# A change to a kernel

A Trainium2 kernel in raw Bass. Each change is traced through the code before it is run; then its result is given, and at the end why.

## The inputs

From the reference program:

~~~python
kernel_name = 'mk_decoder_postln_d1_seqx_r8_27a9ef'
~~~

The reference program's inputs, by name, type and shape:

~~~text
x: float32 [32, 128, 128]
ctx_1024: float32 [32, 128, 128]
L0_attn_W_in: float32 [512, 128]
L0_attn_conv_w: float32 [256, 1, 4]
L0_attn_conv_b: float32 [256]
L0_attn_W_x: float32 [96, 256]
L0_attn_W_dt: float32 [256, 64]
L0_attn_b_dt: float32 [256]
L0_attn_A_log: float32 [256, 16]
L0_attn_D_skip: float32 [256]
L0_attn_W_out: float32 [128, 256]
L0_xattn_W_Q: float32 [128, 128]
L0_xattn_W_K: float32 [128, 128]
L0_xattn_W_V: float32 [128, 128]
L0_xattn_W_O: float32 [128, 128]
L0_ffn_w_red: float32 [128, 16]
L0_ffn_wg: float32 [8, 16]
L0_ffn_w1: float32 [8, 128, 512]
L0_ffn_b1: float32 [8, 512]
L0_ffn_w2: float32 [8, 512, 128]
L0_ffn_b2: float32 [8, 128]
~~~

## The kernel

This version passes the check below. Parts that the changes do not touch are left out, as marked.

~~~python
from contextlib import ExitStack
import numpy as np
import concourse.bass as bass
from concourse import mybir
ALU = mybir.AluOpType
ACT = mybir.ActivationFunctionType
AX = mybir.AxisListType
F32 = mybir.dt.float32
BF16 = mybir.dt.bfloat16
I32 = mybir.dt.int32
U32 = mybir.dt.uint32
P = 128
NSEQ = 32
UB = 4
UN = NSEQ // UB
UT = UB * P
H, DH = 8, 16
HV = H // 2
EI, NST, RANK = 256, 16, 64
NE, FF = 8, 512
FC = FF // P
TOK = NSEQ * P
CAP = 2 * TOK
# ... lines 24 to 29 left out
EPS = 1e-5
def at_least(eng, sem, n):
    if isinstance(n, int) and n <= 0:
        return
    eng.wait_ge(sem, n)
class Chain:
    def __init__(self, eng, sem):
        self.eng, self.sem, self.done, self.n = eng, sem, 0, 0
    def __call__(self, ins):
        self.n += 1
        ins.then_inc(self.sem, 1)
        self.eng.wait_ge(self.sem, self.done + self.n)
    def enter(self, rounds, per_round):
        self.before, self.per_round = self.done + self.n, per_round
        self.done, self.n = self.before + rounds * per_round, 0
    def leave(self, rounds):
        assert self.n == self.per_round, f"a round has {self.n} steps"
        self.done, self.n = self.before + rounds * self.per_round, 0
def decoder_program(nc, x_t, x_tok, ctx_t, wz_t, wx_t, wx_rows, wdt_t, small, a_log, wout_t, wqkvo_t,
                    wred_t, wg, w1b, w2, b2, consts, out):
    ctx = ExitStack()
    with ctx:
        def sb(name, shape, dt=F32):
            return ctx.enter_context(nc.sbuf_tensor(name, shape, dt))
        def sem(name):
            return ctx.enter_context(nc.semaphore(name))
        lists = nc.dram_tensor("expert_lists", [(NE + 1) * CAP, ROW], F32, kind="Internal").ap()
        bias_parts = nc.dram_tensor("bias_parts", [3, NE * P], BF16, kind="Internal").ap()
        ps = ctx.enter_context(nc.psum_tensor("ps", [P, 8, 512], F32))
        W0, W1, W2, CT = ps[:, 4, :], ps[:, 5, :], ps[:, 6, :], ps[:, 7, :]
        wz = sb("wz", [P, EI]); wx = sb("wx", [P, 2, 2 * NST]); wxr = sb("wxr", [RANK, EI]); wdt = sb("wdt", [RANK, EI])
        sm = sb("sm", [P, 4])
# ... lines 62 to 69 left out
        rank = cst[:, o:o + UB * NE]; o += UB * NE
# ... lines 71 to 74 left out
        ones_b = sb("ones_b", [P, P], BF16); before = sb("before", [P, P], BF16)
# ... lines 76 to 79 left out
        v = sb("v", [P, 14, 2]); dn = sb("dn", [P, 3, 2 * NST])
        STEPS = 7
        rpow = sb("rpow", [P, STEPS, 2 * NST])
# ... lines 83 to 93 stand in the diff
        VW = H * (2 * DH + DH)
        vbd = sb("vbd", [P, 2, UB, VW])
        mx = sb("mx", [P, 2, P]); E = sb("E", [P, 4, H, P])
        xt = E[:, :, :, :].rearrange("p j h q -> p (j h q)").rearrange("p (u t) -> p u t", u=UN)
# ... lines 98 to 106 stand in the diff
        ge = sb("ge", [1, 2, NT * NE]); tab = sb("tab", [1, 2, NT], I32); pad_at = sb("pad_at", [1, NE], I32)
        BW = NE
        bf = sb("bf", [P, 3, BW]); bp = sb("bp", [P, 3, BW], BF16)
# ... lines 110 to 119 left out
        st3 = sb("st3", [P, NX, 6]); mv3 = sb("mv3", [P, 4, NX])
        ve3 = sb("ve3", [P, NX]); rs3 = sb("rs3", [P, NX]); nb3 = sb("nb3", [P, NX])
        S = {n: sem(n) for n in (
# ... lines 123 to 133 stand in the diff
        ck_in = [sem(f"ck_in{u}") for u in range(UN)]
        xk_in = [sem(f"xk_in{p}") for p in range(2)]
        ct_in_s = [sem(f"ctx_in{p}") for p in range(2)]
        rows_out = [sem(f"rows_out{k}") for k in range(2 * UB)]
        rows_in = [sem(f"rows_in{k}") for k in range(NX)]
# ... lines 139 to 145 stand in the diff
        def schedule2(eng, group, chain=None, per_round=0):
            for n in range(5):
                group(n, n // 2, n % 2)
# ... lines 149 to 159 left out
        def _(sp):
            def load(n):
                par, cols = n % 2, bass.ds(n * UT, UT)
                at_least(sp, S["ln1_var"], n - 1)
                sp.dma_start(xk[:, par, :], x_tok[:, cols]).then_inc(xk_in[par], 16)
                at_least(sp, S["v_ready"], n - 1)
                sp.dma_start(ct_in[:, par, :], ctx_t[:, cols]).then_inc(ct_in_s[par], 16)
            def early(n):
                cols = bass.ds(n * UT, UT)
# ... lines 169 to 180 stand in the diff
            early(2)
            early(3)
            load(0)
            early(4)
            early(5)
            sp.dma_start(bf[:, 0, :], b2).then_inc(S["bias_in"], 16)
# ... lines 187 to 189 left out
            sp.wait_ge(S["bias_out"], 1)
            sp.dma_start(bias_parts.rearrange("k (p f) -> p k f", p=P), bp[:, :, :]).then_inc(S["bias_back"], 16)
            sp.wait_ge(S["bias_back"], 16)
            sp.wait_ge(S["memset_done"], 4)
            sp.dma_start(bias[0:3, :], bias_parts).then_inc(S["bias_back"], 16)
# ... lines 195 to 201 stand in the diff
            for e in range(NE // 2):
                at = sp.value_load(pad_at[0:1, e:e + 1], min_val=0, max_val=NE * CAP)
                sp.dma_start(lists[bass.ds(at, P), :], pad[:, :]).then_inc(S["pads_out"], 16)
            sp.wait_ge(S["table_ready"], 1)
            first = sp.value_load(tab[0:1, 0, 0:1], min_val=0, max_val=NE * CAP)
            for n, q in enumerate(rows_out):
                sp.wait_ge(q, 16 * (UN // 2 + n // UB))
            sp.wait_ge(S["pads_out"], 16 * NE)
            def group(n, k, par):
                if isinstance(n, int) and n >= NG:
                    return
                for s in range(GT):
# ... lines 214 to 221 left out
                    sp.dma_start(xr[:, slot, :], lists[bass.ds(at, P), :]).then_inc(rows_in[slot], 16)
                    row = at // CAP * P
                    sp.dma_start(w1t[:, slot, :], w1b[bass.ds(row, P), :]).then_inc(w1_in[slot], 16)
# ... lines 225 to 231 left out
        def _(pe):
            mm, tr = nc.tensor.matmul, nc.tensor.transpose
# ... lines 234 to 243 left out
            def gates(u):
                pe.wait_ge(xt_in[u], 16)
                if u == 0:
                    pe.wait_ge(S["gate_in"], 16)
                at_least(pe, S["z_gated"], u - 1)
                for c in range(2):
                    last = mm(ps[:, 2 * (u % 2) + c, :], wz[:, c * P:(c + 1) * P], xt[:, u, :], start=True, stop=True)
                last.then_inc(S["z_ready"], 1)
            def keys(u):
                pe.wait_ge(ck_in[u], 16)
                if u == 0:
# ... lines 255 to 265 stand in the diff
                if real(u):
                    pe.wait_ge(S["g_ready"], u + 1)
                    if u == 0:
# ... lines 269 to 284 stand in the diff
                    last.then_inc(S["x1T_ready"], 1)
            def queries(u):
                if real(u):
                    pe.wait_ge(S["x1T_copied"], u + 1)
                    at_least(pe, S["ln2_sum"], u - 1)
# ... lines 290 to 292 left out
                    mm(W2, wqkvo[:, 0, :], x1T[:, :], start=True, stop=True).then_inc(S["q_ready"], 1)
# ... lines 294 to 301 left out
            def score(u, j):
                if real(u):
# ... lines 304 to 306 left out
                    if u == 0:
                        pe.wait_ge(S["k_copied"], UN)
                        pe.wait_ge(S["z_gated"], UN)
                    at_least(pe, S["recip_ready"], i - 1)
                    for hh in range(2):
                        half = slice(hh * P // 2, (hh + 1) * P // 2)
# ... lines 313 to 321 left out
            def context(u, j):
                if real(u):
                    pe.wait_ge(S["attn_ready"], UB * u + j + 1)
                    if j == 0:
                        pe.wait_ge(S["v_copied"], u + 1)
                        at_least(pe, S["ctx_copied"], u)
                    for odd in range(2):
                        for pair in range(H // 2):
                            at = (2 * pair + odd) * 2 * DH + pair * 2 * DH
                            last = mm(CT[pair * 2 * DH:(pair + 1) * 2 * DH, j * P:(j + 1) * P],
                                      vbd[:, u % 2, j, at:at + 2 * DH], E[:, j, 2 * pair + odd, :],
                                      start=(odd == 0), stop=(odd == 1))
                    last.then_inc(S["ctx_ready"], 1)
            def project(u):
                if real(u):
                    pe.wait_ge(S["ctx_copied"], u + 1)
                    at_least(pe, S["diff_ready"], u)
                    pe.wait_ge(S["qbd_ready"], min(u + 2, UN))
                    for b in range(UB):
                        last = mm(W2[:, b * P:(b + 1) * P], ctT[:, b, :], wqkvo[:, 3, :],
                                  start=True, stop=True)
                    last.then_inc(S["proj"], 1)
            def turn_x2(u):
# ... lines 345 to 351 stand in the diff
            def route_logits(u):
                if real(u):
                    pe.wait_ge(S["x2T_copied"], u + 1)
                    pe.wait_ge(S["qbd_ready"], min(u + 3, UN))
                    pe.wait_ge(S["ln2_sum"], u + 1)
                    for t in range(UB):
                        last = mm(W2[:, t * NE:(t + 1) * NE], x2T[:, t, :], wr[:, :], start=True, stop=True)
                    last.then_inc(S["logits"], 1)
# ... lines 360 to 369 stand in the diff
                        last = mm(pos[:, t * NE:], ones_b[:, :], oh[:, 0:UB - t, :],
# ... lines 371 to 406 stand in the diff
            pe.wait_ge(S["experts_in"], 16)
            pe.wait_ge(S["bias_back"], 32)
            def turn_rows(t, k, slot):
                pe.wait_ge(rows_in[slot], 16 * (k + 1))
                at_least(pe, S["rowT_copied"], t)
# ... lines 412 to 446 left out
        def _(act):
# ... lines 448 to 461 left out
            for n in range(STEPS):
                A(rpow[:, n, :], dn[:, 1, :], ACT.Exp, scale=-float(2 ** n)).then_inc(S["decay"], 1)
            def gate(u):
                act.wait_ge(S["z_ready"], u + 1)
                A(sz[:, u, :, :], ps[:, 2 * (u % 2):2 * (u % 2) + 2, :], ACT.Silu).then_inc(S["z_gated"], 1)
            def copy_keys(u):
                act.wait_ge(S["k_ready"], u + 1)
                A(kt[:, u, :], ps[:, 5 + 2 * (u % 2), :], ACT.Identity).then_inc(S["k_copied"], 1)
            def exps(u, j):
                if real(u):
                    act.wait_ge(S["shifted"], UB * u + j + 1)
                    A(E[:, j, :, :], E[:, j, :, :], ACT.Exp).then_inc(S["exp_ready"], 1)
            def normed_x1(u):
                if real(u):
                    act.wait_ge(S["ln1_shift"], u + 1)
                    at_least(act, S["x1T_ready"], u)
                    at_least(act, S["x1_kept"], u)
                    for b in range(UB):
                        last = A(x1[:, b, :], xs[:, b, :], ACT.Identity, bias=nb[:, b:b + 1], scale=rs[:, b:b + 1])
                    last.then_inc(S["x1_ready"], 1)
            def keep_x1(u):
                if real(u):
                    act.wait_ge(S["x1_ready"], u + 1)
                    at_least(act, S["ln2_sum"], u - 1)
                    A(x1r[:, u % 2, :, :], x1[:, :, :], ACT.Identity).then_inc(S["x1_kept"], 1)
            def copy_x1T(u):
                if real(u):
                    act.wait_ge(S["x1T_ready"], u + 1)
                    at_least(act, S["q_ready"], u)
                    A(x1T[:, :], W1, ACT.Identity).then_inc(S["x1T_copied"], 1)
            def head_queries(u):
                if real(u):
                    act.wait_ge(S["q_ready"], u + 1)
                    at_least(act, S["scores"], UB * (u - 1))
                    for v_ in range(HV):
                        last = A(qbd[:, u % 2, v_, :, :], W2, ACT.Identity, scale=hmask[:, v_:v_ + 1])
                    last.then_inc(S["qbd_ready"], 1)
            def copy_values(u):
                if real(u):
                    act.wait_ge(S["v_ready"], u + 1)
                    at_least(act, S["ctx_ready"], UB * (u - 1))
                    if u < 2:
                        act.wait_ge(S["vbd_zeroed"], 2)
                    A(vbd[:, u % 2, :, :].rearrange("p b (h w) -> p b h w", w=3 * DH)[:, :, :, 0:DH],
                      W1, ACT.Identity).then_inc(S["v_copied"], 1)
# ... lines 507 to 511 left out
            def normed_x2(u):
                if real(u):
                    act.wait_ge(S["ln2_shift"], u + 1)
                    if u >= 2:
                        for t in range(UB):
                            act.wait_ge(rows_out[u % 2 * UB + t], 16 * ((u + 1) // 2))
                    A(x2[:, u % 2, :, P + 1], ids, ACT.Identity, bias=base[:, u:u + 1])
                    for b in range(UB):
                        last = A(x2[:, u % 2, b, 0:P], xs2[:, b, :], ACT.Identity, bias=nb2[:, b:b + 1],
                                 scale=rs2[:, b:b + 1])
                    last.then_inc(S["x2_ready"], 1)
            def copy_x2T(u):
                if real(u):
                    act.wait_ge(S["x2T_ready"], u + 1)
                    at_least(act, S["logits"], u)
                    A(x2T[:, :, :], W0, ACT.Identity).then_inc(S["x2T_copied"], 1)
            def route_exp(u):
                if real(u):
# ... lines 530 to 552 stand in the diff
                at = act.value_load(pad_at[0:1, e:e + 1], min_val=0, max_val=NE * CAP)
                act.dma_start(lists[bass.ds(at, P), :], pad[:, :]).then_inc(S["pads_out"], 16)
            def copy_rows(t, n, s, slot):
                act.wait_ge(S["rowT"], t + 1)
                if not isinstance(t, int) or t >= GT:
                    at_least(act, S["hidden"], t - GT + 1)
# ... lines 559 to 561 left out
                A(xrT[:, s, :], ps[:, 0, 0:P], ACT.Identity).then_inc(S["rowT_copied"], 1)
# ... lines 563 to 587 left out
        def _(dve):
# ... lines 589 to 597 left out
            V.tensor_copy(pad[:, P:P + 1], pad[:, 0:1]).then_inc(S["pad_ready"], 1)
            dve.wait_ge(S["delta_in"], 32)
            V.tensor_reduce(dlt[:, :], wxr[:, :], AX.X, ALU.add).then_inc(S["dlt_ready"], 1)
            dve.wait_ge(S["router_in"], 32)
            link(V.tensor_tensor(g8[:, 0:16], wgs[:, :], wgs[:, :], ALU.mult))
            V.tensor_reduce(g8[:, 16:17], g8[:, 0:16], AX.X, ALU.add).then_inc(S["router_norm"], 1)
            dve.wait_ge(S["delta_raw"], 1)
            dve.wait_ge(S["skip_in"], 16)
# ... lines 606 to 626 left out
            V.tensor_tensor(dn3[:, 1], dn3[:, 0], delta, ALU.mult).then_inc(S["dax"], 1)
# ... lines 628 to 638 left out
            for c in range(2):
                last = V.tensor_scalar(yd[:, c, :], yd[:, c, :], sm[:, 2 + c:3 + c], None, ALU.add)
            last.then_inc(S["yd_ready"], 1)
            def router():
                dve.wait_ge(S["router_pow"], 1)
                link(V.tensor_scalar(g8[:, 18:19], g8[:, 17:18], 1e-4, None, ALU.max))
# ... lines 645 to 651 stand in the diff
                link(V.tensor_copy(wr[:, :], W2[:, 16:16 + NE]))
                dve.wait_ge(S["bias_in"], 16)
                for n in range(3):
                    link(V.tensor_copy(bp[:, n, :], bf[:, n, :]))
                    if n < 2:
                        link(V.tensor_tensor(bf[:, n + 1, :], bf[:, n, :], bp[:, n, :], ALU.subtract))
                V.tensor_copy(pr[:, 0, :], wr[:, :]).then_inc(S["bias_out"], 1)
            def variance(st, mv, ve, done):
                V.tensor_tensor(mv[:, 1], st[:, :, 1], st[:, :, 4], ALU.subtract)
                link(V.scalar_tensor_tensor(mv[:, 2], st[:, :, 2], P * EPS, st[:, :, 5], ALU.add, ALU.add))
# ... lines 662 to 674 stand in the diff
                    pp = 2 * (j % 2)
                    link(V.tensor_reduce(mx[:, j % 2, :], ps[:, pp:pp + 2, :].rearrange("p g (h q) -> p q (g h)", h=4),
                                         AX.X, ALU.max))
            def shift(u, j):
                if real(u):
                    pp = 2 * (j % 2)
                    at_least(dve, S["ctx_ready"], UB * u + j - 3)
                    V.tensor_tensor(E[:, j, :, :], ps[:, pp:pp + 2, :].rearrange("p g (h q) -> p (g h) q", h=4),
                                    mx[:, j % 2, :].unsqueeze(1).to_broadcast([P, H, P]),
                                    ALU.subtract).then_inc(S["shifted"], 1)
            def inverse(u, j):
                if real(u):
                    i = UB * u + j
                    dve.wait_ge(S["summed"], i + 1)
                    at_least(dve, S["attn_ready"], i - 1)
                    V.reciprocal(re[:, j % 2, :], ps[:, 2 * (j % 2), 0:P]).then_inc(S["recip_ready"], 1)
            def last_weights():
                jj = UB - 1
                dve.wait_ge(S["recip_ready"], UB * UN)
                V.tensor_tensor(E[:, jj, :, :], E[:, jj, :, :],
                                re[:, jj % 2, :].unsqueeze(1).to_broadcast([P, H, P]), ALU.mult)
                dve.wait_ge(S["attn_ready"], UB * UN - 1)
                V.tensor_copy(mx[0:1, 0, 0:1], re[0:1, jj % 2, 0:1]).then_inc(S["attn_ready"], 1)
# ... lines 698 to 706 stand in the diff
            def ln1(u):
                if real(u):
                    dve.wait_ge(S["mixed"], u + 1)
                    dve.wait_ge(xk_in[u % 2], 16 * (u // 2 + 1))
# ... lines 711 to 717 stand in the diff
                    at_least(dve, S["x2_ready"], u)
                    dve.wait_ge(S["x1_kept"], u + 1)
# ... lines 720 to 785 stand in the diff
            link(V.tensor_scalar(cn[0:1, 1, :], rank[0:1, 0:NE], float(-CAP), float(NE * CAP), ALU.mult, ALU.add))
            V.tensor_tensor(pad_at[:, :], cn[0:1, 1, :], cn[0:1, 0, :], ALU.add).then_inc(S["counts"], 1)
            link(V.tensor_scalar(cn[0:1, 3, :], cn[0:1, 0, :], float(P - 1), 1.0 / P, ALU.add, ALU.mult))
            link(V.tensor_scalar(cni[:, :], cn[0:1, 3, :], 1.0 / 256 - 0.5, None, ALU.add))
            link(V.tensor_copy(cn[0:1, 4, :], cni[:, :]))
            link(V.tensor_tensor_scan(cn[0:1, 5, :], cn[0:1, 4, :], cn[0:1, 4, :], 0.0, ALU.add, ALU.bypass))
# ... lines 792 to 802 left out
            V.tensor_scalar(tab[:, 1, :], tb[:, 0, :], float(NE - 1), None, ALU.min).then_inc(S["table_ready"], 1)
            def group(n, k, par):
                whole = isinstance(n, int)
                for s in range(GT):
                    t = n * GT + s
                    if s == 0 and (not whole or n >= 2):
                        dve.wait_ge(S["rstd3"], n - 1)
                        lo, hi = par * GT, par * GT + GT
                        V.tensor_tensor(nb3[:, lo:hi], mv3[:, 0, lo:hi], rs3[:, lo:hi],
                                        ALU.mult).then_inc(S["shift3"], 1)
                    if not whole or 2 <= t < NT + 2:
# ... lines 814 to 817 left out
                        V.scalar_tensor_tensor(rsd[:, slot, :], ps[:, 4 + slot % 2, 0:P], xr[:, slot, P:P + 1],
                                               xr[:, slot, 0:P], ALU.mult, ALU.add).then_inc(S["res_ready"], 1)
                        dve.wait_ge(S["res_ready"], t - 1)
                        link(V.bn_stats(st3[:, slot, :], rsd[:, slot, :]))
                    if s == 1 and (not whole or 1 <= n <= NG):
                        lo = (1 - par) * GT
                        variance(st3[:, lo:lo + GT, :], mv3[:, :, lo:lo + GT], ve3[:, lo:lo + GT], S["var3"])
                        if not whole or n >= 3:
                            for slot in range(lo, lo + GT):
                                dve.wait_ge(final_out[slot], 16 * (k if par == 1 else k - 1))
# ... lines 828 to 830 left out
        def _(pool):
            G = nc.gpsimd
            G.memset(vbd[:, 0, :, :], 0.0).then_inc(S["vbd_zeroed"], 1)
            G.memset(ones3[:, :], 0.0).then_inc(S["memset_done"], 1)
            G.memset(bias[:, :], 0.0).then_inc(S["memset_done"], 1)
            pool.wait_ge(S["memset_done"], 2)
            G.memset(ones3[0:3, :], 1.0).then_inc(S["memset_done"], 1)
            G.iota(tailx[:, :], pattern=[[QR, UB]], base=NE * CAP, channel_multiplier=1).then_inc(S["memset_done"], 1)
            pool.wait_ge(S["router_norm"], 1)
            G.tensor_tensor(g8[:, 17:18], g8[:, 16:17], g8[:, 19:20], ALU.pow).then_inc(S["router_pow"], 1)
            pool.wait_ge(S["pad_ready"], 1)
# ... lines 842 to 845 left out
            def normalize(u, j):
                if real(u) and (u, j) != (UN - 1, UB - 1):
                    pool.wait_ge(S["recip_ready"], UB * u + j + 1)
                    G.tensor_tensor(E[:, j, :, :], E[:, j, :, :],
# ... lines 850 to 895 stand in the diff
                def power():
                    if not whole or 1 <= n <= NG:
                        lo = (1 - par) * GT
# ... lines 899 to 919 left out
            for n, q in enumerate(rows_out):
                pool.wait_ge(q, 16 * (UN // 2 + n // UB))
            pool.wait_ge(S["pads_out"], 16 * NE)
            pool.wait_ge(S["bias_back"], 32)
VECTOR_STEPS_2 = 10
def constants():
# ... lines 926 to 928 left out
    rank = np.tile(NE - np.arange(NE), UB)[None, :].repeat(P, 0).astype(f)
# ... lines 930 to 932 left out
    before = (p[:, None] < p[None, :]).astype(f)
# ... lines 934 to 976 left out
~~~

## The check

Each version is built for the chip and then run in the instruction-level simulator with its race detector on. The run must end, and the outputs must be finite and agree with the reference within bounds. A version can fail by a data race, a semaphore race, a deadlock, NaN or inf, wrong values, a read of memory that it has not written, or a refusal by the build. The simulator fills memory that was never written with NaN and refuses most reads of bytes that still belong to an earlier tile.

## Change 1, to the kernel above

~~~diff
--- before.py
+++ after.py
@@ -83,11 +83,11 @@
         yd = sb("yd", [P, 2, P]); wsum = sb("wsum", [P, 2, P])
         wr = sb("wr", [P, NE]); g8 = sb("g8", [NE, 20]); wgT = sb("wgT", [16, NE])
         xk = sb("xk", [P, 2, UT]); ct_in = sb("ct_in", [P, 2, UT])
-        sz = sb("sz", [P, UN, 2, UT]); g = sb("g", [P, 2, UT])
+        sz = sb("sz", [P, UN, 2, UT])
         w2s = sz[:, 0:UN // 2, :, :].rearrange("p u c t -> p (u c t)")
-        xs = sb("xs", [P, UB, P]); st = sb("st", [P, UB, 6]); mv = sb("mv", [P, 4, UB])
+        xs = sb("xs", [P, UB, P]); st = sb("st", [P, UB, 6]); mv = sb("mv", [P, UB, 2]); nm = sb("nm", [P, UB])
         ve = sb("ve", [P, UB]); rs = sb("rs", [P, UB]); nb = sb("nb", [P, UB])
-        xs2 = sb("xs2", [P, UB, P]); st2 = sb("st2", [P, UB, 6]); mv2 = sb("mv2", [P, 4, UB])
+        xs2 = sb("xs2", [P, UB, P]); st2 = sb("st2", [P, UB, 6]); mv2 = sb("mv2", [P, UB, 2]); nm2 = sb("nm2", [P, UB])
         ve2 = sb("ve2", [P, UB]); rs2 = sb("rs2", [P, UB]); nb2 = sb("nb2", [P, UB])
         x1 = sb("x1", [P, UB, P]); x1r = sb("x1r", [P, 2, UB, P]); x1T = sb("x1T", [P, UT])
         qbd = sb("qbd", [P, 2, HV, UB, P]); kt = sb("kt", [P, UN, UT])
@@ -98,9 +98,9 @@
         ck = qbd[:, :, :, :, :].rearrange("p k h b q -> p (k h b q)").rearrange("p (u t) -> p u t", u=UN)
         re = sb("re", [P, 2, P]); ctT = sb("ctT", [P, UB, P])
         x2 = sb("x2", [P, 2, UB, ROW]); x2T = sb("x2T", [P, UB, P])
-        df = sb("df", [P, UB, NE]); er = sb("er", [P, UB, NE]); rk = sb("rk", [P, UB, NE])
+        df = sb("df", [P, UB, NE]); least = sb("least", [P, UB, NE]); below = sb("below", [P, UB, NE]); er = sb("er", [P, UB, NE]); rk = sb("rk", [P, UB, NE])
         r4 = sb("r4", [P, 6, UB]); oh = sb("oh", [P, UB, NE], BF16)
-        seen = sb("seen", [P, 2, NE], BF16); cu = sb("cu", [P, NE]); pr = sb("pr", [P, UB, NE])
+        base_b = sb("base_b", [P, UB * NE], BF16); seen = sb("seen", [P, 2, NE], BF16); cu = sb("cu", [P, NE]); pr = sb("pr", [P, UB, NE])
         idx = sb("idx", [P, 2, UB], U32)
         pad = sb("pad", [P, ROW]); tailx = sb("tailx", [QR, UB], U32)
         tb = sb("tb", [1, 12, NT]); cn = sb("cn", [P, 8, NE]); cni = sb("cni", [1, NE], I32)
@@ -123,11 +123,11 @@
             "delta_in mix_in skip_in gate_in router_in consts_in weights_in qkvo_in experts_in bias_in bias_out bias_back memset_done vbd_zeroed ones_done mix_rows dlt_ready "
             "delta_pre delta_raw exp_a ln_c a_exp dax decay yd_ready router_norm router_pow wg_turned wgT_ready "
             "router_mm "
-            "z_ready z_gated g_ready mixed ln1_var ln1_rstd ln1_shift x1_ready x1_kept x1T_ready "
+            "z_ready z_gated g_ready mixed ln1_var ln1_eps ln1_rstd ln1_shift x1_ready x1_kept x1T_ready "
             "x1T_copied q_ready qbd_ready k_ready k_copied v_ready v_copied "
             "scores shifted exp_ready summed recip_ready attn_ready ctx_ready ctx_copied "
-            "proj ln2_sum ln2_var ln2_rstd ln2_shift x2_ready x2T_ready x2T_copied logits diff_ready "
-            "gate_exp onehot pos_ready idx_ready pads_out pad_ready counts table_ready "
+            "proj ln2_sum ln2_var ln2_eps ln2_rstd ln2_shift x2_ready x2T_ready x2T_copied logits diff_ready "
+            "gate_exp ranked best below onehot counted pos_ready placed score_ready seen_ready idx_ready pads_out pad_ready counts table_ready "
             "dve act pool rowT rowT_copied hidden gelu y_ready res_ready var3 rstd3 "
             "shift3 out_ready ids_kept").split()}
         xt_in = [sem(f"xt_in{u}") for u in range(UN)]
@@ -139,7 +139,7 @@
         w1_in = [sem(f"w1_in{k}") for k in range(NX)]
         final_out = [sem(f"final_out{k}") for k in range(NX)]
         def schedule(unit):
-            for a in range(-2, UN + 2):
+            for a in range(-2, UN + 3):
                 unit(a)
         def real(u):
             return 0 <= u < UN
@@ -169,12 +169,12 @@
                 sp.dma_start(xt[:, n, :], x_t[:, cols]).then_inc(xt_in[n], 16)
                 sp.dma_start(ck[:, n, :], ctx_t[:, cols]).then_inc(ck_in[n], 16)
             sp.dma_start(wxr[:, :], wx_rows).then_inc(S["delta_in"], 16)
+            sp.dma_start(sm[:, :], small).then_inc(S["skip_in"], 16)
+            sp.dma_start(wz[:, :], wz_t).then_inc(S["gate_in"], 16)
             sp.dma_start(wgs[:, :], wg).then_inc(S["router_in"], 16)
             sp.dma_start(wred[:, :], wred_t).then_inc(S["router_in"], 16)
-            sp.dma_start(sm[:, :], small).then_inc(S["skip_in"], 16)
-            sp.dma_start(wz[:, :], wz_t).then_inc(S["gate_in"], 16)
+            early(0)
             sp.dma_start(wqkvo[:, :, :], wqkvo_t).then_inc(S["qkvo_in"], 16)
-            early(0)
             early(1)
             sp.dma_start(cst[:, :], consts).then_inc(S["consts_in"], 16)
             sp.dma_start(wout[:, :, :], wout_t).then_inc(S["weights_in"], 16)
@@ -195,7 +195,7 @@
             for n in range(2, UN):
                 load(n)
                 if n == UN // 2 + 1:
-                    sp.wait_ge(S["g_ready"], UN // 2)
+                    sp.wait_ge(S["mixed"], UN // 2)
                     sp.dma_start(w2s, w2).then_inc(S["experts_in"], 16)
             sp.wait_ge(S["pad_ready"], 1)
             sp.wait_ge(S["counts"], 2)
@@ -255,11 +255,12 @@
                     pe.wait_ge(S["qkvo_in"], 16)
                 at_least(pe, S["k_copied"], u - 1)
                 mm(ps[:, 5 + 2 * (u % 2), :], wqkvo[:, 1, :], ck[:, u, :], start=True, stop=True).then_inc(S["k_ready"], 1)
-            def router():
+            def router_turn():
                 pe.wait_ge(S["router_norm"], 2)
                 pe.wait_ge(S["consts_in"], 16)
                 pe.wait_ge(S["router_in"], 32)
                 tr(W2[0:16, 0:NE], g8[:, 0:16], ident[0:NE, 0:NE]).then_inc(S["wg_turned"], 1)
+            def router_product():
                 pe.wait_ge(S["wgT_ready"], 1)
                 mm(W2[:, 16:16 + NE], wred[:, :], wgT[:, :], start=True, stop=True).then_inc(S["router_mm"], 1)
             def mix(u):
@@ -269,16 +270,17 @@
                         pe.wait_ge(S["weights_in"], 16)
                     at_least(pe, S["ln1_var"], u)
                     at_least(pe, S["x2T_copied"], u - 3)
+                    at_least(pe, S["placed"], u - 3)
                     for b in range(UB):
                         for c in range(2):
-                            last = mm(W0[:, b * P:(b + 1) * P], g[:, c, b * P:(b + 1) * P], wout[:, c, :],
+                            last = mm(W0[:, b * P:(b + 1) * P], sz[:, u, c, b * P:(b + 1) * P], wout[:, c, :],
                                       start=(c == 0), stop=(c == 1))
                     last.then_inc(S["mixed"], 1)
             def turn_x1(u):
                 if real(u):
                     pe.wait_ge(S["x1_ready"], u + 1)
                     if u == 0:
-                        pe.wait_ge(S["k_copied"], UN)
+                        pe.wait_ge(S["k_copied"], UN - 1)
                     at_least(pe, S["v_copied"], u)
                     for b in range(UB):
                         last = tr(W1[:, b * P:(b + 1) * P], x1[:, b, :], ident)
@@ -345,7 +347,7 @@
                 if real(u):
                     pe.wait_ge(S["x2_ready"], u + 1)
                     pe.wait_ge(S["ln1_var"], min(u + 4, UN))
-                    at_least(pe, S["x2T_copied"], u)
+                    at_least(pe, S["placed"], u)
                     for t in range(UB):
                         last = tr(W0[:, t * P:(t + 1) * P], x2[:, u % 2, t, 0:P], ident)
                     last.then_inc(S["x2T_ready"], 1)
@@ -360,10 +362,12 @@
             def positions(u):
                 if real(u):
                     pe.wait_ge(S["onehot"], u + 1)
-                    pe.wait_ge(S["shifted"], min(UB * (u + 2) + 2, UB * UN))
+                    pe.wait_ge(S["x2T_copied"], u + 1)
+                    at_least(pe, S["seen_ready"], u)
                     kw = dict(skip_group_check=True)
-                    pos = ps[:, 3, 0:UB * NE]
-                    mm(pos, before[:, :], oh[:, :, :], start=True, stop=False, **kw)
+                    pos = W0[:, 0:UB * NE]
+                    mm(pos, ones_b[:, :], base_b[:, :], start=True, stop=False, **kw)
+                    mm(pos, before[:, :], oh[:, :, :], start=False, stop=False, **kw)
                     mm(pos, ones_b[:, :], seen[:, 1 - u % 2, :].unsqueeze(1).to_broadcast([P, UB, NE]),
                        start=False, stop=False, **kw)
                     for t in range(1, UB):
@@ -371,36 +375,42 @@
                                   start=False, stop=(t == UB - 1), **kw)
                     last.then_inc(S["pos_ready"], 1)
             def unit(a):
-                positions(a - 2)
-                project(a - 1)
                 head_sum(a, 1)
+                turn_x1(a + 1)
                 score(a, 2)
                 queries(a + 1)
+                if a == -1:
+                    gates(UN - 1)
+                    keys(UN - 1)
+                positions(a - 2)
                 score(a, 3)
                 mix(a + 2)
+                context(a, 0)
                 values(a + 1)
-                context(a, 0)
                 head_sum(a, 2)
                 head_sum(a, 3)
                 score(a + 1, 0)
-                context(a, 1)
                 turn_x2(a - 1)
                 score(a + 1, 1)
-                context(a, 2)
                 route_logits(a - 1)
                 if a == -2:
-                    router()
-                    for u in range(6, UN):
-                        gates(u)
-                        keys(u)
-                turn_x1(a + 2)
+                    router_turn()
+                    gates(UN - 3)
+                    keys(UN - 3)
+                    router_product()
+                    gates(UN - 2)
+                    keys(UN - 2)
+                context(a, 1)
+                context(a, 2)
                 context(a, 3)
                 head_sum(a + 1, 0)
-            for u in range(6):
+                project(a)
+            for u in range(UN - 3):
                 gates(u)
                 keys(u)
             schedule(unit)
-            pe.wait_ge(S["idx_ready"], UN)
+            pe.wait_ge(S["seen_ready"], UN)
+            pe.wait_ge(S["placed"], UN)
             mm(W0[:, 0:NE], ones_b[:, :], seen[:, 1, :], start=True, stop=True).then_inc(S["counts"], 1)
             XT = ps[:, 0, 0:P]
             pe.wait_ge(S["table_ready"], 1)
@@ -530,23 +540,29 @@
                     act.wait_ge(S["diff_ready"], u + 1)
                     A(er[:, :, :], df[:, :, :], ACT.Exp).then_inc(S["gate_exp"], 1)
             def unit(a):
+                head_queries(a)
+                if a == 0:
+                    gate(UN - 1)
+                    copy_keys(UN - 1)
+                    nc.scalar.preload_act_table_set("exp_and_others")
+                exps(a - 1, 2)
+                copy_values(a)
+                exps(a - 1, 3)
+                normed_x2(a - 2)
+                copy_x2T(a - 2)
                 exps(a, 0)
+                keep_x1(a)
+                route_exp(a - 2)
                 copy_context(a - 1)
-                route_exp(a - 2)
+                exps(a, 1)
+                normed_x1(a + 1)
+                if a == -1:
+                    gate(UN - 2)
+                    copy_keys(UN - 2)
                 copy_x1T(a + 1)
-                exps(a, 1)
-                head_queries(a + 1)
-                exps(a, 2)
-                exps(a, 3)
-                normed_x2(a - 1)
-                copy_values(a + 1)
-                keep_x1(a + 1)
-                normed_x1(a + 2)
-                copy_x2T(a - 1)
-            for u in range(UN):
+            for u in range(UN - 2):
                 gate(u)
                 copy_keys(u)
-            nc.scalar.preload_act_table_set("exp_and_others")
             schedule(unit)
             act.wait_ge(S["counts"], 2)
             for e in range(NE // 2, NE):
@@ -645,7 +661,9 @@
                 link(V.reciprocal(g8[:, 18:19], g8[:, 18:19]))
                 V.tensor_scalar(g8[:, 0:16], wgs[:, :], g8[:, 18:19], None, ALU.mult).then_inc(S["router_norm"], 1)
                 dve.wait_ge(S["consts_in"], 16)
+                link(V.tensor_scalar(base_b[:, :], rank, float(-CAP // P), float(NE * CAP // P), ALU.mult, ALU.add))
                 link(V.tensor_copy(before[:, :], before_f))
+            def router_kept():
                 dve.wait_ge(S["wg_turned"], 1)
                 V.tensor_copy(wgT[:, :], W2[0:16, 0:NE]).then_inc(S["wgT_ready"], 1)
                 dve.wait_ge(S["router_mm"], 1)
@@ -662,13 +680,16 @@
                 V.scalar_tensor_tensor(mv[:, 0], mv[:, 1], 0.5, st[:, :, 1], ALU.mult, ALU.subtract)
                 link(V.scalar_tensor_tensor(mv[:, 3], mv[:, 1], 0.25, mv[:, 1], ALU.mult, ALU.mult))
                 V.scalar_tensor_tensor(ve, mv[:, 2], 1.0 / P, mv[:, 3], ALU.mult, ALU.add).then_inc(done, 1)
-            def layer_norm(xs, st, mv, ve, done):
+            def layer_norm(xs, st, mv, nm, done):
                 for b in range(UB):
                     last = V.bn_stats(st[:, b, :], xs[:, b, :])
                 link(last)
-                variance(st, mv, ve[:, :], done)
+                for b in range(UB):
+                    last = V.bn_aggr(mv[:, b, :], st[:, b, :])
+                link(last)
+                V.tensor_reduce(nm[:, :], mv[:, :, 0:1], AX.X, ALU.add, negate=True).then_inc(done, 1)
             lg = W2[:, 0:UB * NE].rearrange("p (t e) -> p t e", t=UB)
-            pos = ps[:, 3, 0:UB * NE].rearrange("p (t e) -> p t e", t=UB)
+            pos = W0[:, 0:UB * NE].rearrange("p (t e) -> p t e", t=UB)
             def maximum(u, j):
                 if real(u):
                     dve.wait_ge(S["scores"], UB * u + j + 1)
@@ -698,9 +719,8 @@
             def early_gate(u):
                 dve.wait_ge(S["yd_ready"], 1)
                 dve.wait_ge(S["z_gated"], u + 1)
-                at_least(dve, S["mixed"], u)
                 for c in range(2):
-                    last = V.tensor_tensor(g[:, c, :].rearrange("p (b l) -> p b l", b=UB),
+                    last = V.tensor_tensor(sz[:, u, c, :].rearrange("p (b l) -> p b l", b=UB),
                                            sz[:, u, c, :].rearrange("p (b l) -> p b l", b=UB),
                                            yd[:, c, :].unsqueeze(1).to_broadcast([P, UB, P]), ALU.mult)
                 last.then_inc(S["g_ready"], 1)
@@ -711,7 +731,7 @@
                     at_least(dve, S["x1_ready"], u)
                     link(V.tensor_tensor(xs[:, :, :], W0.rearrange("p (b d) -> p b d", b=UB),
                                          xk[:, u % 2, :].rearrange("p (b d) -> p b d", b=UB), ALU.add))
-                    layer_norm(xs, st, mv, ve, S["ln1_var"])
+                    layer_norm(xs, st, mv, nm, S["ln1_var"])
             def ln2(u):
                 if real(u):
                     dve.wait_ge(S["proj"], u + 1)
@@ -720,66 +740,61 @@
                     V.tensor_tensor(xs2[:, :, :], W2.rearrange("p (b d) -> p b d", b=UB),
                                     x1r[:, u % 2, :, :], ALU.add).then_inc(S["ln2_sum"], 1)
                     dve.wait_ge(S["ln2_sum"], u + 1)
-                    layer_norm(xs2, st2, mv2, ve2, S["ln2_var"])
+                    layer_norm(xs2, st2, mv2, nm2, S["ln2_var"])
             def best_logit(u):
                 if real(u):
                     dve.wait_ge(S["logits"], u + 1)
                     link(V.tensor_reduce(r4[:, 0, :], lg, AX.X, ALU.max))
-                    V.tensor_tensor(df[:, :, :], lg, r4[:, 0, :].unsqueeze(2).to_broadcast([P, UB, NE]),
-                                    ALU.subtract).then_inc(S["diff_ready"], 1)
-            def choose(u):
-                if real(u):
-                    dve.wait_ge(S["diff_ready"], u + 1)
-                    link(V.scalar_tensor_tensor(rk[:, :, :].rearrange("p t e -> p (t e)"),
-                                                df[:, :, :].rearrange("p t e -> p (t e)"), 0.0, rank,
-                                                ALU.is_ge, ALU.mult))
-                    link(V.tensor_reduce(r4[:, 1, :], rk[:, :, :], AX.X, ALU.max))
-                    link(V.tensor_tensor(oh[:, :, :], rank.rearrange("p (t e) -> p t e", t=UB),
-                                         r4[:, 1, :].unsqueeze(2).to_broadcast([P, UB, NE]), ALU.is_equal))
+                    top = r4[:, 0, :].unsqueeze(2).to_broadcast([P, UB, NE])
+                    V.tensor_tensor(least[:, :, :], lg, top, ALU.is_ge)
+                    V.tensor_tensor(df[:, :, :], lg, top, ALU.subtract).then_inc(S["diff_ready"], 1)
+            def best_rank(u):
+                if real(u):
+                    dve.wait_ge(S["ranked"], u + 1)
+                    V.tensor_reduce(r4[:, 1, :], rk[:, :, :], AX.X, ALU.max).then_inc(S["best"], 1)
+            def count(u):
+                if real(u):
+                    dve.wait_ge(S["onehot"], u + 1)
                     V.tensor_reduce(cu[:, :], oh[:, :, :].rearrange("p t e -> p e t"), AX.X,
-                                    ALU.add).then_inc(S["onehot"], 1)
+                                    ALU.add).then_inc(S["counted"], 1)
             def own_positions(u):
                 if real(u):
                     dve.wait_ge(S["pos_ready"], u + 1)
                     link(V.tensor_tensor(pr[:, :, :], pos, oh[:, :, :], ALU.mult))
-            def places(u):
-                if real(u):
-                    par = u % 2
-                    dve.wait_ge(S["onehot"], u + 1)
-                    V.tensor_tensor(seen[:, par, :], seen[:, 1 - par, :], cu[:, :], ALU.add)
-                    link(V.tensor_reduce(r4[:, 2, :], pr[:, :, :], AX.X, ALU.add))
-                    link(V.scalar_tensor_tensor(r4[:, 3, :], r4[:, 1, :], float(-CAP), r4[:, 2, :],
-                                                ALU.mult, ALU.add))
+                    V.tensor_reduce(r4[:, 2, :], pr[:, :, :], AX.X, ALU.add).then_inc(S["placed"], 1)
+            def gate_score(u):
+                if real(u):
                     dve.wait_ge(S["gate_exp"], u + 1)
                     link(V.tensor_reduce(r4[:, 4, :], er[:, :, :], AX.X, ALU.add))
-                    V.reciprocal(x2[:, par, :, P], r4[:, 4, :])
-                    V.tensor_scalar(idx[:, par, :], r4[:, 3, :], float(NE * CAP), None,
-                                    ALU.add).then_inc(S["idx_ready"], 1)
+                    V.reciprocal(x2[:, u % 2, :, P], r4[:, 4, :]).then_inc(S["score_ready"], 1)
             def unit(a):
-                if a < 0:
-                    early_gate(a + 2)
+                if a == -1:
+                    early_gate(0)
+                    early_gate(1)
+                    router()
+                shift(a - 1, 2)
+                maximum(a - 1, 3)
+                shift(a - 1, 3)
+                ln1(a + 1)
+                if a == -1:
+                    router_kept()
+                inverse(a - 1, 2)
+                inverse(a - 1, 3)
+                if a == UN:
+                    last_weights()
+                maximum(a, 0)
+                shift(a, 0)
+                best_logit(a - 2)
                 maximum(a, 1)
-                best_logit(a - 2)
+                best_rank(a - 2)
                 shift(a, 1)
-                choose(a - 2)
+                gate_score(a - 2)
+                count(a - 2)
                 inverse(a, 0)
-                own_positions(a - 2)
                 ln2(a - 1)
                 inverse(a, 1)
                 maximum(a, 2)
-                shift(a, 2)
-                maximum(a, 3)
-                shift(a, 3)
-                ln1(a + 2)
-                if a == -2:
-                    router()
-                inverse(a, 2)
-                places(a - 2)
-                inverse(a, 3)
-                if a == UN - 1:
-                    last_weights()
-                maximum(a + 1, 0)
-                shift(a + 1, 0)
+                own_positions(a - 2)
             schedule(unit)
             dve.wait_ge(S["counts"], 1)
             link(V.tensor_copy(cn[:, 0, :], W0[:, 0:NE]))
@@ -850,46 +865,80 @@
                                     re[:, j % 2, :].unsqueeze(1).to_broadcast([P, H, P]),
                                     ALU.mult).then_inc(S["attn_ready"], 1)
             def gate(u):
-                if real(u) and u >= 2:
-                    pool.wait_ge(S["z_gated"], u + 1)
-                    if u == 2:
-                        pool.wait_ge(S["yd_ready"], 1)
-                    at_least(pool, S["mixed"], u)
-                    for c in range(2):
-                        last = G.tensor_tensor(g[:, c, :].rearrange("p (b l) -> p b l", b=UB),
-                                               sz[:, u, c, :].rearrange("p (b l) -> p b l", b=UB),
-                                               yd[:, c, :].unsqueeze(1).to_broadcast([P, UB, P]), ALU.mult)
-                    last.then_inc(S["g_ready"], 1)
+                if u == 2:
+                    pool.wait_ge(S["g_ready"], 2)
+                pool.wait_ge(S["z_gated"], u + 1)
+                for c in range(2):
+                    last = G.tensor_tensor(sz[:, u, c, :].rearrange("p (b l) -> p b l", b=UB),
+                                           sz[:, u, c, :].rearrange("p (b l) -> p b l", b=UB),
+                                           yd[:, c, :].unsqueeze(1).to_broadcast([P, UB, P]), ALU.mult)
+                last.then_inc(S["g_ready"], 1)
             def ln1_power(u):
                 if real(u):
                     pool.wait_ge(S["ln1_var"], u + 1)
                     at_least(pool, S["x1_ready"], u)
+                    G.tensor_scalar(ve[:, :], mv[:, :, 1], EPS, None, ALU.add).then_inc(S["ln1_eps"], 1)
+                    pool.wait_ge(S["ln1_eps"], u + 1)
                     G.tensor_tensor(rs[:, :], ve[:, :], mh[:, :], ALU.pow).then_inc(S["ln1_rstd"], 1)
                     pool.wait_ge(S["ln1_rstd"], u + 1)
-                    G.tensor_tensor(nb[:, :], mv[:, 0], rs[:, :], ALU.mult).then_inc(S["ln1_shift"], 1)
+                    G.tensor_tensor(nb[:, :], nm[:, :], rs[:, :], ALU.mult).then_inc(S["ln1_shift"], 1)
             def ln2_power(u):
                 if real(u):
                     pool.wait_ge(S["ln2_var"], u + 1)
                     at_least(pool, S["x2_ready"], u)
+                    G.tensor_scalar(ve2[:, :], mv2[:, :, 1], EPS, None, ALU.add).then_inc(S["ln2_eps"], 1)
+                    pool.wait_ge(S["ln2_eps"], u + 1)
                     G.tensor_tensor(rs2[:, :], ve2[:, :], mh[:, :], ALU.pow).then_inc(S["ln2_rstd"], 1)
                     pool.wait_ge(S["ln2_rstd"], u + 1)
-                    G.tensor_tensor(nb2[:, :], mv2[:, 0], rs2[:, :], ALU.mult).then_inc(S["ln2_shift"], 1)
-            def scatter(u):
+                    G.tensor_tensor(nb2[:, :], nm2[:, :], rs2[:, :], ALU.mult).then_inc(S["ln2_shift"], 1)
+            def ranks(u):
+                if real(u):
+                    pool.wait_ge(S["diff_ready"], u + 1)
+                    G.tensor_tensor(rk[:, :, :], least[:, :, :], rank.rearrange("p (t e) -> p t e", t=UB),
+                                    ALU.mult).then_inc(S["ranked"], 1)
+            def onehots(u):
+                if real(u):
+                    pool.wait_ge(S["best"], u + 1)
+                    at_least(pool, S["placed"], u)
+                    G.tensor_tensor(below[:, :, :], rank.rearrange("p (t e) -> p t e", t=UB),
+                                    r4[:, 1, :].unsqueeze(2).to_broadcast([P, UB, NE]),
+                                    ALU.subtract).then_inc(S["below"], 1)
+                    pool.wait_ge(S["below"], u + 1)
+                    G.tensor_scalar(oh[:, :, :], below[:, :, :], 0.0, None, ALU.is_equal).then_inc(S["onehot"], 1)
+            def places(u):
+                if real(u):
+                    par = u % 2
+                    pool.wait_ge(S["counted"], u + 1)
+                    G.tensor_tensor(seen[:, par, :], seen[:, 1 - par, :], cu[:, :], ALU.add).then_inc(S["seen_ready"], 1)
+                    pool.wait_ge(S["placed"], u + 1)
+                    G.tensor_copy(idx[:, par, :], r4[:, 2, :]).then_inc(S["idx_ready"], 1)
+            def scatter(u, half):
                 if real(u):
                     pool.wait_ge(S["idx_ready"], u + 1)
-                    for t in range(UB):
+                    pool.wait_ge(S["score_ready"], u + 1)
+                    for t in (2 * half, 2 * half + 1):
                         G.indirect_dma_start(
                             out=lists, out_offset=bass.IndirectOffsetOnAxis(ap=idx[:, u % 2, t:t + 1], axis=0),
                             in_=x2[:, u % 2, t, :], in_offset=None).then_inc(rows_out[u % 2 * UB + t], 16)
             def unit(a):
-                gate(a + 2)
-                normalize(a, 0)
+                if a == -2:
+                    gate(2)
+                ln2_power(a - 1)
                 normalize(a, 1)
-                ln2_power(a - 1)
-                ln1_power(a + 2)
+                places(a - 2)
+                scatter(a - 2, 0)
                 normalize(a, 2)
                 normalize(a, 3)
-                scatter(a - 2)
+                ranks(a - 1)
+                ln1_power(a + 2)
+                if a == -2:
+                    for u in range(3, UN - 1):
+                        gate(u)
+                if a == -1:
+                    gate(UN - 1)
+                onehots(a - 1)
+                scatter(a - 2, 1)
+                normalize(a + 1, 0)
             schedule(unit)
             def group(n, k, par):
                 whole = isinstance(n, int)
~~~

### Trace

1. Hunks in order.
 - Buffers: `g` goes. `mv`/`mv2` become [P,4,2]. `nm`, `nm2`, `least`, `below` and `base_b` (bf16) are new.
 - Nine semaphores are added: `ln1_eps`, `ln2_eps`, `ranked`, `best`, `below`, `counted`, `placed`, `score_ready`, `seen_ready`. The schedule runs a = -2..10.
 - SP: load order changes; the `w2s` load waits on `mixed` 4.
 - PE: the router is split, `mix` reads `sz`, positions move from bank 3 to W0 (bank 4), and the unit is reordered.
 - ACT: `gate(6)`, `gate(7)` and their key copies move into the units.
 - DVE: layer norm uses `bn_aggr`, routing is split, and `router_kept` is separate.
 - Pool: in-place gates, eps add, `ranks`, `onehots`, `places`, half scatters.

2. Space and semaphores. `g` gave back 4 KiB per partition and the new tiles take under 1 KiB. The printed list plus arrays stays below the 256 semaphores on the core, of which some are reserved.

3. Position arithmetic. CAP = 8192, so `-CAP // P` = -64 and `NE * CAP // P` = 512. With rank = 8-e, `base_b` = 64e, exact in bf16. The all-ones product over 128 partitions gives 8192e, the old `r4[:,3]` offset. `base_b` is linked on DVE before `ln1(0)`, and the first `positions(0)` follows `best` and `onehot`, so it is written.

4. W0. Unit a on PE issues `positions(a-2)`, `mix(a+2)`, `turn_x2(a-1)`. `positions(u)` waits `x2T_copied` u+1, so the transpose has been read. `mix(a+2)` waits `placed` a-1, which `own_positions(a-2)` raises after reading `pos`. `turn_x2(a-1)` waits `ln1_var` a+3 and `placed` a-1. Does `start=True` clear another open group? None is open in bank 4; only the first of the positions matmuls has it. The final counts matmul waits `placed` 8.

5. In-place gating. DVE gates 0 and 1, and Pool waits `g_ready` 2 before gating 2, so increments from the two engines cannot mix. `w2s` covers `sz[0:4]`; SP waits `mixed` 4, meaning mixes 0..3 have read all four slots. This replaces the old protection by `g_ready`, which would no longer suffice.

6. Start-up order.
 - PE does gates 0..4; unit -2 has `mix(0)`, `router_turn`, `gates(5)`, `router_product`, `gates(6)`.
 - DVE unit -1: early gates, `router`, `ln1(0)` (needs `mixed` 1), `router_kept`. `wgT_ready` follows, so `router_product` proceeds.
 - Pool unit -2: `gate(2)`, `ln1_power(0)`, gates 3..6. `gate(6)` needs ACT's gate after `normed_x1(0)`, whose `ln1_shift` precedes it on Pool.
 - PE unit -1: `turn_x1(0)` waits `k_copied` 7, so bank 5 (last keys user 6) is free. `queries(0)` then `gates(7)`, `keys(7)` on banks 2, 3 and 7. ACT reaches `gate(7)` after `head_queries(0)`, whose `q_ready` is already raised.
 
 No cycle shows.

7. Aliases. `qbd` overlays `ck`: `head_queries(0)` writes columns 0..2047, that is `ck` 0..3, while `keys(7)` reads 3584..4095. `head_queries(1)` follows `copy_keys(7)` on ACT. `E` overlays `xt`: the first shift follows `score(0,0)`, which waits `z_gated` 8. Both are ordered. W2 is less visible: `queries(0)` must follow `router_kept`'s read of W2[:,16:24], and lines 290-292 are left out; both versions need that order after `ln1(0)`, so nothing printed establishes a fault.

8. Middle unit a, deadlock question.
 - PE `head_sum(a,1)` and `score(a,2)` need DVE `shift(a,1)` and `inverse(a,0)`. `shift(a,1)` follows `best_rank(a-2)`, and `inverse(a,0)` follows `best_rank(a-2)`, `gate_score(a-2)`, `count(a-2)`.
 - `best_rank` needs Pool `ranks(a-2)` in Pool unit a-1, after `normalize(a-1,3)`; its inverse is earlier in DVE unit a.
 - `gate_score` needs ACT `route_exp(a-2)`, ahead of `exps(a,1)`.
 - `count` needs `onehots(a-2)`, preceded on Pool by `ln1_power(a+1)`, whose `ln1(a+1)` is earlier in DVE unit a.
 - `mix(a+2)` waits for `own_positions(a-2)` at DVE's end of unit a, behind `inverse(a,1)`, `ln2(a-1)`, `maximum(a,2)`; PE has already issued `head_sum(a,1)`, `project(a-1)` and `score(a,2)`.
 - `head_sum(a,2)` and `(a,3)` need ACT unit a+1 past `copy_values(a+1)`; `values(a+1)` stands before them.
 - `turn_x2(a-1)` needs `normed_x2(a-1)` behind those exps, and `ln1(a+2)` after `mix(a+2)`.
 - `project(a)` needs `copy_context(a)` in ACT unit a+1. That ACT unit needs `copy_x2T(a-1)` and `route_exp(a-1)`; PE issued `turn_x2(a-1)` and `route_logits(a-1)` before it.
 
 Every wait points backward in the partner's order.

9. Routing buffers.
 - `rk` rewritten by `ranks(u)` follows `onehots(u-1)`, which waited `best` u.
 - `least` and `df` are released by `ranked` and `gate_exp`, waited on by DVE before the next `best_logit`.
 - `oh` is rewritten after `placed` u; the reads by PE and DVE precede that.
 - `cu` is rewritten after `onehot` u+1, behind `places(u-1)` on Pool.
 - `r4[:,2]`: could `own_positions(u+1)` overwrite it before Pool's idx copy? `positions(u+1)` waits `onehot` u+2, and `onehots(u+1)` comes after `places(u)` in the same Pool unit. Closed.

10. `seen` on Pool. The Trainium skill's GPSIMD page warns that successive Pool instructions are no barrier between cores. `places(u)` reads what `places(u-1)` wrote; the intervening `pool.wait_ge(S["idx_ready"], u)` in the scatter waits on a later Pool completion, and both operations use each partition's own core. Overwriting the half that `positions(u-1)` read follows `placed` u.

11. idx and score. `places(u)` follows `count(u)`, after `gate_score(u)`, after `gate_exp` from ACT, which waited `rows_out` in `normed_x2(u)`. So idx and column P of `x2` are not overwritten under a scatter DMA. Each scatter half waits `idx_ready` and `score_ready` u+1; ACT's `x2` rows precede `route_exp`.

12. Layer norm. `bn_aggr` gives mean and variance per block; `nm` is the negated mean through a length-1 reduce, `ve` = var + EPS, each with a completion wait before `pow`. The shift is -mean·rstd, as before. All Pool operands are in SBUF, respecting the PSUM rule in the Trainium skill. Whether `negate` is accepted by the builder is not shown, and nothing speaks against it.

13. End. `turn_x2(7)` and `route_logits(7)` are in PE unit 8, `positions(7)` in unit 9, `places(7)` and both scatters in Pool unit 9, all inside the range to 10. `last_weights` at a = 8 waits `attn_ready` 31, met by `normalize(7,2)` in Pool unit 7. Each row semaphore gets four scatters, matching the final waits.

14. Weighing: no fault is found. The riskiest new access is positions in W0, shared with mix and the transpose; `at_least(pe, S["placed"], u - 3)` closes it. Left-out waits around W2 and the builder's acceptance of new operations carry the remaining risk. The forecast is a pass.

Verdict before the run: it passes the check (chance of passing: 80 in 100).

### Result

The version passed the check. It also gave the right result on a Trainium2 chip.

## Why change 1 passed

A near version failed with a data race:

~~~text
PsumBankConflict: PSUM bank conflict (core 0): PE WRITE(ps) and the earlier DVE READ(ps) both use PSUM bank 4, partitions 0-31, and nothing orders them: the earlier instruction is DVE instruction #385 and engine PE is only synchronized with DVE instructions through #384.
Prior Instruction I-5045 : DVE TensorTensor wait:S[pos_ready]>=8 out=[dt.float32@pr_set:[[32, 128], [1, 32]]] in=[dt.float32@ps_set+2048:[[4096, 128], [1, 32]], dt.bfloat16@oh_set:[[32, 128], [1, 32]]] op=AluOpType.mult  update:S[dve]++1
[cut]
~~~

From that version to this one:

~~~diff
--- before.py
+++ after.py
@@ -411,4 +411,5 @@
             schedule(unit)
             pe.wait_ge(S["seen_ready"], UN)
+            pe.wait_ge(S["placed"], UN)
             mm(W0[:, 0:NE], ones_b[:, :], seen[:, 1, :], start=True, stop=True).then_inc(S["counts"], 1)
             XT = ps[:, 0, 0:P]
~~~

`pos` now sits in `W0[:, 0:UB * NE]`, bank 4, where it had been in bank 3. The final counts matmul also writes `W0[:, 0:NE]`. DVE's last reader of the bank before that matmul is `own_positions(7)`. Its multiply waits `pos_ready` 8, and the reduce after it raises `placed` to 8.

`pe.wait_ge(S["seen_ready"], UN)` does not cover that read. `seen_ready` comes from Pool's `places(7)`, which adds after `counted` 8, and `count(7)` precedes `own_positions(7)` on DVE. PE is therefore tied to DVE only as far as the count, likely instruction #384. `pe.wait_ge(S["placed"], UN)` adds the missing edge: `link` holds the reduce until the multiply is done.

The near version lacks only this line. Its message names DVE #385, a multiply with `wait:S[pos_ready]>=8` reading `ps_set+2048` (4 banks of 512 floats) and `oh_set`, against a PE write to bank 4. The writer is likely the counts matmul.

The rule is in the message and in the Trainium skill's PSUM page: different engines' accesses to one bank and quadrant must be ordered. In the kernel before the change, `pos` in bank 3 kept these two accesses apart.

The trace in hindsight. The forecast was right. Step 4 decided it with "The final counts matmul waits `placed` 8", though without saying why `seen_ready` is not enough; step 14 ranked positions in W0 as the riskiest access, but named only the `mix` wait as what closes it.

Step 13 is false: "Each row semaphore gets four scatters, matching the final waits". Those waits are 64 for the first four semaphores and 80 for the last four, so the latter need a fifth increment, not in the printed lines.
Step 3: "8192e, the old `r4[:,3]` offset" omits 65536, which the old code added afterwards in `idx`.
Step 8: `head_sum(a,2)` does not need ACT "past `copy_values(a+1)`"; `exps(a, 2)` precedes it.

Step 7 rested on left-out lines for W2, and step 12 left open `negate`; the pass settles both for the check.

To carry over. When a result moves into a PSUM bank that a later matmul reuses, find the last reader of the result and check that the later write waits on a semaphore raised after that read. A wait on a parallel branch, such as `seen_ready` here, does not cover it.
